# A change to a kernel

A Trainium2 kernel in raw Bass. Each change is traced through the code before it is run; then its result is given, and at the end why.

## The inputs

From the reference program:

~~~python
kernel_name = 'mk_conv_preact_d2_conv_nchw256_r4_9e6244'
_drawn_inputs = setup_inputs
def setup_inputs(seed: int=0):
    np.random.seed(seed)
    _w = jnp.asarray
    def _rec_inputs():
        import jax
        import jax.numpy as jnp
        _gk = jax.random.key(seed)
        x = -0.000125 + 0.9999 * jax.random.normal(jax.random.fold_in(_gk, 1), (2, 64, 64, 64), jnp.float32)
        return x
    x = _rec_inputs()
    def _L0_conv_setup():
        import jax, jax.numpy as jnp
        import numpy as np
        B, N, D = (2, 64, 64)
        key = jax.random.key(seed)
        ks = jax.random.split(key, 9)
        s = 1.0 / np.sqrt(D)
        return {'pair_repr': jax.random.normal(ks[0], (B, N, N, D), dtype=jnp.float32), 'Wa': jax.random.uniform(ks[1], (D, D), jnp.float32, -s, s), 'ba': jax.random.uniform(ks[2], (D,), jnp.float32, -s, s), 'Wb': jax.random.uniform(ks[3], (D, D), jnp.float32, -s, s), 'bb': jax.random.uniform(ks[4], (D,), jnp.float32, -s, s), 'Wg': jax.random.uniform(ks[5], (D, D), jnp.float32, -s, s), 'bg': jax.random.uniform(ks[6], (D,), jnp.float32, -s, s), 'Wo': jax.random.uniform(ks[7], (D, D), jnp.float32, -s, s), 'bo': jax.random.uniform(ks[8], (D,), jnp.float32, -s, s)}
    _L0_conv_all = _L0_conv_setup()
    _L0_conv_in = {k: v for k, v in _L0_conv_all.items() if k in ('Wa', 'ba', 'Wb', 'bb', 'Wg', 'bg', 'Wo', 'bo')}
    del _L0_conv_all
    def _L1_conv_setup():
        import jax, jax.numpy as jnp
        import numpy as np
        from jax import lax
        B, C, H, W = (8, 64, 32, 32)
        KS = 4
        key = jax.random.key(seed)
        x = jax.random.normal(key, (B, C, H, W), dtype=jnp.float32)
        k1 = jnp.array([1.0, 3.0, 3.0, 1.0], dtype=jnp.float32)
        k2 = jnp.outer(k1, k1)
        k2 = k2 / k2.sum() * 4.0
        filt = jnp.broadcast_to(k2[None, None, :, :], (C, 1, KS, KS)).astype(jnp.float32)
        return {'x': x, 'filt': filt}
    _L1_conv_all = _L1_conv_setup()
    _L1_conv_in = {k: v for k, v in _L1_conv_all.items() if k in ('filt',)}
    del _L1_conv_all
    return {'x': x, 'L0_conv_Wa': _L0_conv_in['Wa'], 'L0_conv_ba': _L0_conv_in['ba'], 'L0_conv_Wb': _L0_conv_in['Wb'], 'L0_conv_bb': _L0_conv_in['bb'], 'L0_conv_Wg': _L0_conv_in['Wg'], 'L0_conv_bg': _L0_conv_in['bg'], 'L0_conv_Wo': _L0_conv_in['Wo'], 'L0_conv_bo': _L0_conv_in['bo'], 'L1_conv_filt': _L1_conv_in['filt']}
def setup_inputs(seed=0):
    import zlib
    import numpy as np
    out = dict(_drawn_inputs(seed))
    spreads = {}
    factors = {}
    for name, (base, spread) in spreads.items():
        noise = np.random.default_rng([zlib.crc32(name.encode()), seed]).standard_normal(out[name].shape)
        drawn = base * np.exp(spread * noise) if base else spread * noise
        out[name] = jnp.asarray(drawn.astype(out[name].dtype))
    for name, factor in factors.items():
        out[name] = (out[name] * factor).astype(out[name].dtype)
    return out
~~~

## The kernel

This version passes the check below.

~~~python
import numpy as np
import concourse.bass as bass
from concourse import mybir
from contextlib import ExitStack
BLOCKS = 8
ROWS = 8
CHUNKS = 8
TAPS = 16
def mask_columns():
    p = np.arange(128)
    chunk = p // 16
    average = (chunk[:, None] == chunk[None, :]) / 16.0
    spread = np.full((128, 64), 1 / 16.0)
    select = chunk[:, None] == np.arange(CHUNKS)[None, :]
    last = p % BLOCKS == BLOCKS - 1
    above = (p[:, None] == p[None, :] + 1) & ~last[None, :]
    return [m.astype(np.float32) for m in (average, spread, select, np.eye(128), above, last[:, None])]
def parameter_columns(Wa, ba, Wb, bb, Wg, bg, Wo, bo, filt):
    weights = np.zeros((128, 4, 128), np.float32)
    for n, m in enumerate((Wa, Wg, Wb, Wo)):
        weights[:64, n, :64] = m
        weights[64:, n, 64:] = m
    cols = np.tile(np.stack([ba, bg], axis=1), (2, 1))
    rows = np.tile(np.concatenate([bb, bo])[None, :], (128, 1))
    taps = filt.reshape(2, CHUNKS, 2, 2, TAPS).transpose(1, 3, 0, 2, 4).reshape(16, 4 * TAPS)
    return [weights.reshape(128, 512), cols, rows, np.repeat(taps, BLOCKS, axis=0)]
def preact_pair_mix_blur(nc, x, params, out):
    fp32 = mybir.dt.float32
    ALU = mybir.AluOpType
    ACT = mybir.ActivationFunctionType
    B, C, H, D = x.shape
    WP = 2 * CHUNKS
    PAIRS = B * C // 2
    WAVES = PAIRS // WP
    CH = CHUNKS // 2
    GP = 2 * CH
    GROUPS = PAIRS // GP
    EPS = 1e-5
    x_nat = x.rearrange("b (g t) j d -> (t j) (b g) d", t=2)
    def slab_view(t, w, p2):
        b, h = divmod(w, WAVES // B)
        return t[b, h * 2 * WP:(h + 1) * 2 * WP, :, :].rearrange(
            "(c p t) (q r) d -> p c (t q) (r d)", p=2, t=2, q=BLOCKS)[p2]
    ctx = ExitStack()
    with ctx:
        def sb(name, shape):
            return ctx.enter_context(nc.sbuf_tensor(name, shape, fp32))
        def pb(name, shape):
            return ctx.enter_context(nc.psum_tensor(name, shape, fp32))
        def sem(name):
            return ctx.enter_context(nc.semaphore(name))
        par = sb("par", [128, params.shape[1]])
        ends = np.cumsum([0, 128, 64, CHUNKS, 128, 128, 1, 4 * 128, 2, 2 * D, 4 * TAPS]).tolist()
        average, spread, select, ident, above, last_block, wbd, bcol, brow, ftap = (
            par[:, a:b] for a, b in zip(ends, ends[1:]))
        MASKS = ends[6]
        W_A, W_G, W_B, W_O = (wbd[:, 128 * n:128 * n + 128] for n in range(4))
        bb = brow[:, 0:D].rearrange("p (n d) -> p n d", n=1)
        bo = brow[:, D:2 * D].rearrange("p (n d) -> p n d", n=1)
        ftap = ftap.rearrange("p (n a b) -> p n a b", a=4, b=4)
        own_taps = sb("own_taps", [128, 2, 2, 6])
        xs = sb("xs", [128, WAVES, 2, ROWS, D])
        xnat = sb("xnat", [128, PAIRS, D])
        xb = sb("xb", [128, WAVES, 2, ROWS, D])
        rt = sb("rt", [128, GROUPS, CH * 128])
        abd = sb("abd", [128, 2, CH, 2, 2, 64])
        bsb = sb("bsb", [128, 2, CH, 128])
        gate = sb("gate", [128, 2, CH * 128])
        zt = sb("zt", [128, WAVES, ROWS, 128])
        x1 = sb("x1", [128, WAVES, 2, ROWS + 1, D])
        y = sb("y", [128, WAVES, 2, ROWS, D])
        prod = sb("prod", [128, WAVES - 1, 2, 3, ROWS, D])
        part = sb("part", [128, 2, WAVES, 2, 2, 6])
        mv = sb("mv", [128, 2, WAVES, 2, 2])
        mean = sb("mean", [128, 2, WAVES, 2])
        dev = sb("dev", [128, 2, WAVES, 2])
        second = sb("second", [128, 2, WAVES, 2])
        veps = sb("veps", [128, 2, WAVES, 2])
        norm = sb("norm", [128, 2, WAVES, 2, 2])
        sel = sb("sel", [128, 2, WAVES, 2, CHUNKS])
        share = sb("share", [128, 2, WAVES, 2, CHUNKS])
        scal = sb("scal", [128, WAVES, 2, CHUNKS])
        coef = sb("coef", [128, WAVES, 2, 6])
        pad = sb("pad", [128, WAVES, 2])
        offs = sb("offs", [128, 2, 2])
        diag = sb("diag", [128, TAPS // 4, 128])
        half = sb("half", [128, 2 * WAVES])
        warm = sb("warm", [128, 1])
        zeros = sb("zeros", [128, 128])
        ps_t = pb("ps_t", [128, 512])
        ps_a = pb("ps_a", [128, 512])
        ps_b = pb("ps_b", [128, 512])
        ps_g = pb("ps_g", [128, 512])
        ps_ab = pb("ps_ab", [128, 512])
        ps_o = pb("ps_o", [128, 1024])
        ps_s = pb("ps_s", [128, 512])
        ps_stat = ps_s[:, 0:128]
        ps_row = ps_o[:, 0:128]
        masks_in, params_in = sem("masks_in"), sem("params_in")
        xs_in = [[sem(f"xs_in{w}_{p2}") for p2 in range(2)] for w in range(WAVES)]
        nat_in = [sem(f"nat_in{g}") for g in range(GROUPS)]
        stored = sem("stored")
        half_set, abd_zeroed = sem("half_set"), sem("abd_zeroed")
        zeros_set = sem("zeros_set")
        dve_step = sem("dve_step")
        to_stat, stat_done = sem("to_stat"), sem("stat_done")
        stat_read = sem("stat_read")
        rstd_done = sem("rstd_done")
        taps_ready, diag_ready = sem("taps_ready"), sem("diag_ready")
        xb_ready = sem("xb_ready")
        t_done, rt_ready, rt0_dve = sem("t_done"), sem("rt_ready"), sem("rt0_dve")
        a_done, abd_ready = sem("a_done"), sem("abd_ready")
        b_done, bsb_ready = sem("b_done"), sem("bsb_ready")
        g_done, gate_ready = sem("g_done"), sem("gate_ready")
        ab_done, zt_ready = sem("ab_done"), sem("zt_ready")
        o_done, x1_ready = sem("o_done"), sem("x1_ready")
        row_done, row_ready = sem("row_done"), sem("row_ready")
        coef_ready, base_ready = sem("coef_ready"), sem("base_ready")
        pool_tap = sem("pool_tap")
        y_pool, y_dve = sem("y_pool"), sem("y_dve")
        prod_ready = sem("prod_ready")
        offs_ready, last_base = sem("offs_ready"), sem("last_base")
        sum_pe, last_sum_ready = sem("sum_pe"), sem("last_sum_ready")
        block = ctx.enter_context(nc.Block())
        XJOBS = [range(0, 1), range(1, 2), range(2, WAVES)]
        X1JOB = len(XJOBS)
        STATS = [(0, 0), (0, 1), (0, 2), (1, 0), (1, 1), (1, 2), (2, 0), (2, 1), (2, 2)]
        STATS += [(X1JOB + w, step) for w in range(WAVES) for step in range(2)]
        def nth(job, step):
            return STATS.index((job, step)) + 1
        WARM = (8, 2, 2, 3)
        DVE0 = range(2, 4)
        def scalar_of(g, c, k):
            n = CH * (g % 2) + c
            return scal[:, g // 2, k, n:n + 1]
        @block.sync
        def _(sp):
            def load_slab(w):
                for p2 in range(2):
                    sp.dma_start(xs[:, w, p2, :, :].rearrange("p r d -> p (r d)"),
                                 slab_view(x, w, p2)).then_inc(xs_in[w][p2], 16)
            def load_nat(g):
                sp.dma_start(xnat[:, g * GP:(g + 1) * GP, :],
                             x_nat[:, g * GP:(g + 1) * GP, :]).then_inc(nat_in[g], 16)
            load_slab(0)
            sp.dma_start(par[:, 0:MASKS], params[:, 0:MASKS]).then_inc(masks_in, 16)
            load_nat(0)
            sp.dma_start(par[:, MASKS:], params[:, MASKS:]).then_inc(params_in, 16)
            load_slab(1)
            load_nat(1)
            load_nat(2)
            load_slab(2)
            load_slab(3)
            for g in range(3, GROUPS):
                load_nat(g)
            for w in range(WAVES):
                for p2 in range(2):
                    if w == WAVES - 2:
                        sp.wait_ge(y_pool, 2 * w + p2 + 1)
                    else:
                        sp.wait_ge(y_dve, 2 * w + p2 + 1 if w < WAVES - 2 else 2 * (w - 1) + p2 + 1)
                    sp.dma_start(slab_view(out, w, p2),
                                 y[:, w, p2, :, :].rearrange("p r d -> p (r d)")).then_inc(stored, 16)
            sp.wait_ge(stored, 16 * 2 * WAVES)
        @block.gpsimd
        def _(pool):
            nc.gpsimd.memset(half[:], -0.5).then_inc(half_set, 1)
            pool.wait_ge(half_set, 1)
            def inverse_root(job, k, ws):
                pool.wait_ge(stat_read, nth(job, 1))
                v = veps[:, k, ws.start:ws.stop, :].rearrange("p w n -> p (w n)")
                nc.gpsimd.tensor_tensor(norm[:, k, ws.start:ws.stop, 0, :], v.rearrange("p (w n) -> p w n", n=2),
                                        half[:, 0:2 * len(ws)].rearrange("p (w n) -> p w n", n=2),
                                        ALU.pow).then_inc(rstd_done, 1)
            def x1_inverse_root(w):
                inverse_root(X1JOB + w, 1, range(w, w + 1))
            def add_bo(w):
                for p2 in range(2):
                    pool.wait_ge(xs_in[w][p2], 16)
                    nc.gpsimd.tensor_tensor(xb[:, w, p2, :, :], xs[:, w, p2, :, :],
                                            bo.broadcast_to([128, ROWS, D]), ALU.add).then_inc(xb_ready, 1)
            taps_done = [0]
            def link(ins):
                taps_done[0] += 1
                ins.then_inc(pool_tap, 1)
                pool.wait_ge(pool_tap, taps_done[0])
            def right_product(w):
                pool.wait_ge(coef_ready, w + 1)
                link(nc.gpsimd.tensor_scalar(prod[:, w, 0, 0, :, 0:D - 1], x1[:, w, 0, 0:ROWS, 1:D],
                                             coef[:, w, 0, 1:2], None, ALU.mult))
            def edge_and_right(w, p2, right):
                pool.wait_ge(base_ready, 2 * w + p2 + 1)
                left, edge = y[:, w, p2, :, 0:D - 1], y[:, w, p2, :, D - 1:D]
                nc.gpsimd.tensor_scalar(edge, edge, coef[:, w, p2, 5:6], None, ALU.add)
                if right:
                    link(nc.gpsimd.tensor_tensor(left, left, prod[:, w, p2, 0, :, 0:D - 1], ALU.add))
            def below_right(w, p2, n):
                pool.wait_ge(prod_ready, n)
                left = y[:, w, p2, :, 0:D - 1]
                nc.gpsimd.tensor_tensor(left, left, prod[:, w, p2, 2, :, 0:D - 1], ALU.add).then_inc(y_pool, 1)
            def all_taps(w, p2, steps):
                n = 2 * w + 3 * p2
                if 0 in steps:
                    pool.wait_ge(prod_ready, n + 1)
                    edge_and_right(w, p2, True)
                if 1 in steps:
                    pool.wait_ge(prod_ready, n + 2)
                    link(nc.gpsimd.tensor_tensor(y[:, w, p2, :, :], y[:, w, p2, :, :], prod[:, w, p2, 1, :, :],
                                                 ALU.add))
                    below_right(w, p2, n + 3)
            inverse_root(0, 0, XJOBS[0])
            pool.wait_ge(params_in, 16)
            add_bo(0)
            pool.wait_ge(taps_ready, 1)
            for n in range(TAPS // 4):
                last = nc.gpsimd.tensor_scalar(diag[:, n, :], ident, own_taps[:, (WAVES - 1) % 2, 1, n:n + 1], None,
                                               ALU.mult)
            last.then_inc(diag_ready, 1)
            inverse_root(1, 0, XJOBS[1])
            add_bo(1)
            add_bo(2)
            inverse_root(2, 0, XJOBS[2])
            add_bo(3)
            x1_inverse_root(0)
            for w in range(WAVES - 2):
                right_product(w)
                edge_and_right(w, 0, True)
                below_right(w, 0, 2 * w + 1)
                edge_and_right(w, 1, False)
                below_right(w, 1, 2 * w + 2)
                x1_inverse_root(w + 1)
            all_taps(WAVES - 2, 0, (0, 1))
            all_taps(WAVES - 2, 1, (0,))
            x1_inverse_root(WAVES - 1)
            all_taps(WAVES - 2, 1, (1,))
        @block.scalar
        def _(act):
            act.wait_ge(half_set, 1)
            nc.scalar.activation(warm[:], half[:, 0:1], ACT.Sigmoid)
            def transposed_out(g):
                act.wait_ge(t_done, g + 1)
                job = min(g // 2, 2)
                act.wait_ge(stat_read, nth(job, 2))
                chunks = range(CH) if g > 0 else range(DVE0.start)
                for c in chunks:
                    n = slice(c * 128, c * 128 + 128)
                    last = nc.scalar.activation(rt[:, g, n], ps_t[:, n], ACT.Identity,
                                                bias=scalar_of(g, c, 1), scale=scalar_of(g, c, 0))
                last.then_inc(rt_ready, 1)
            def a_out(g):
                act.wait_ge(a_done, g + 1)
                if g >= 2:
                    act.wait_ge(ab_done, g - 1)
                src = ps_a[:].rearrange("p (c t j) -> p c t j", c=CH, t=2)
                for p2 in range(2):
                    for i2 in range(2):
                        last = nc.scalar.activation(
                            abd[64 * i2:64 * i2 + 64, g % 2, :, p2, i2, :],
                            src[64 * p2:64 * p2 + 64, :, i2, :], ACT.Identity,
                            bias=bcol[64 * p2:64 * p2 + 64, 0:1])
                last.then_inc(abd_ready, 1)
            def gate_out(g):
                act.wait_ge(g_done, g + 1)
                if g >= 2:
                    act.wait_ge(zt_ready, g - 1)
                nc.scalar.activation(gate[:, g % 2, :], ps_g[:], ACT.Sigmoid,
                                     bias=bcol[:, 1:2]).then_inc(gate_ready, 1)
            def filter_base(w, p2):
                act.wait_ge(coef_ready, w + 1)
                nc.scalar.activation(y[:, w, p2, :, :], x1[:, w, p2, 0:ROWS, :], ACT.Identity,
                                     bias=coef[:, w, p2, 4:5], scale=coef[:, w, p2, 0:1]).then_inc(base_ready, 1)
            def filter_product(w, p2, k):
                row, col = (k + 1) // 2, (k + 1) % 2
                act.wait_ge(row_ready, w + 1)
                nc.scalar.activation(prod[:, w, p2, k, :, 0:D - col], x1[:, w, p2, row:row + ROWS, col:D], ACT.Copy,
                                     scale=coef[:, w, p2, k + 1:k + 2]).then_inc(prod_ready, 1)
            transposed_out(0)
            act.wait_ge(params_in, 16)
            act.wait_ge(abd_zeroed, 1)
            for g in range(GROUPS):
                a_out(g)
                if g + 1 < GROUPS:
                    transposed_out(g + 1)
                if g % 2 == 0 and g >= 4:
                    for p2 in range(2):
                        filter_base(g // 2 - 2, p2)
                gate_out(g)
                if g % 2 == 0 and g >= 4:
                    for p2 in range(2):
                        filter_product(g // 2 - 2, p2, 2)
            w = WAVES - 2
            filter_base(w, 0)
            filter_product(w, 0, 0)
            filter_base(w, 1)
            filter_product(w, 0, 1)
            filter_product(w, 0, 2)
            filter_product(w, 1, 0)
            filter_product(w, 1, 1)
            last = WAVES - 1
            act.wait_ge(offs_ready, 1)
            nc.scalar.activation(y[:, last, 0, :, :], x1[:, last, 0, 0:ROWS, :], ACT.Identity,
                                 bias=offs[:, 0, 0:1], scale=own_taps[:, last % 2, 0, 0:1]).then_inc(last_base, 1)
            filter_product(w, 1, 2)
            act.wait_ge(sum_pe, 1)
            nc.scalar.activation(y[:, last, 1, :, :], ps_a[:].rearrange("p (r d) -> p r d", d=D), ACT.Identity,
                                 bias=offs[:, 1, 0:1]).then_inc(last_sum_ready, 1)
        @block.vector
        def _(dve):
            steps = [0]
            def link(ins):
                steps[0] += 1
                ins.then_inc(dve_step, 1)
                dve.wait_ge(dve_step, steps[0])
            def product_done(job, step):
                dve.wait_ge(stat_done, nth(job, step))
            def partition_stats(k, ws, halves):
                for w in ws:
                    for p2 in range(2):
                        last = nc.vector.bn_aggr(
                            mv[:, k, w, p2, :], part[:, k, w, p2, 0:halves, :].rearrange("p a b -> p (a b)"))
                last.then_inc(to_stat, 1)
            def group_stats(job, k, ws):
                s = slice(ws.start, ws.stop)
                n = 2 * len(ws)
                ps = ps_stat[:, 0:n].rearrange("p (w n) -> p w n", n=2)
                product_done(job, 0)
                nc.vector.tensor_copy(mean[:, k, s, :], ps).then_inc(stat_read, 1)
                dve.wait_ge(stat_read, nth(job, 0))
                if job == X1JOB + WAVES - 1:
                    nc.vector.scalar_tensor_tensor(
                        offs[:], mean[:, 1, WAVES - 1, :].rearrange("p (n o) -> p n o", o=1).broadcast_to([128, 2, 2]),
                        -1.0, own_taps[:, (WAVES - 1) % 2, :, 4:6], ALU.mult, ALU.mult).then_inc(offs_ready, 1)
                link(nc.vector.tensor_tensor(dev[:, k, s, :], mv[:, k, s, :, 0], mean[:, k, s, :], ALU.subtract))
                link(nc.vector.tensor_tensor(dev[:, k, s, :], dev[:, k, s, :], dev[:, k, s, :], ALU.mult))
                nc.vector.tensor_tensor(second[:, k, s, :], dev[:, k, s, :], mv[:, k, s, :, 1],
                                        ALU.add).then_inc(to_stat, 1)
            def group_variance(job, k, ws):
                s = slice(ws.start, ws.stop)
                product_done(job, 1)
                nc.vector.tensor_scalar_add(veps[:, k, s, :],
                                            ps_stat[:, 0:2 * len(ws)].rearrange("p (w n) -> p w n", n=2),
                                            EPS).then_inc(stat_read, 1)
            def minus_mean_rstd(job, k, ws):
                s = slice(ws.start, ws.stop)
                dve.wait_ge(rstd_done, job + 1)
                link(nc.vector.scalar_tensor_tensor(norm[:, k, s, 1, :], mean[:, k, s, :], -1.0, norm[:, k, s, 0, :],
                                                    ALU.mult, ALU.mult))
            def x_stats(w):
                for p2 in range(2):
                    dve.wait_ge(xs_in[w][p2], 16)
                    last = nc.vector.bn_stats(part[:, 0, w, p2, 0, :], xs[:, w, p2, :, :].rearrange("p r d -> p (r d)"))
                link(last)
            def x_shares(job):
                for p2 in range(2):
                    for w in XJOBS[job]:
                        nc.vector.tensor_copy(share[:, p2, w, 0, :], select)
                        last = nc.vector.tensor_scalar(share[:, p2, w, 1, :], select, mean[:, 0, w, p2:p2 + 1], -1.0,
                                                       ALU.mult, ALU.mult)
                link(last)
            def x_scalars(job):
                ws = XJOBS[job]
                dve.wait_ge(rstd_done, job + 1)
                for w in ws:
                    last = nc.vector.tensor_tensor(
                        sel[:, :, w, :, :].rearrange("p n k c -> p n (k c)"),
                        share[:, :, w, :, :].rearrange("p n k c -> p n (k c)"),
                        norm[:, 0, w, 0, :].rearrange("p (n o) -> p n o", o=1).broadcast_to([128, 2, 2 * CHUNKS]),
                        ALU.mult)
                last.then_inc(to_stat, 1)
            def scalars_out(job):
                ws = XJOBS[job]
                product_done(job, 2)
                n = len(ws) * 2 * CHUNKS
                nc.vector.tensor_copy(scal[:, ws.start:ws.stop, :, :].rearrange("p w k c -> p (w k c)"),
                                      ps_stat[:, 0:n]).then_inc(stat_read, 1)
            def b_out(g):
                dve.wait_ge(b_done, g + 1)
                if g >= 2:
                    dve.wait_ge(ab_done, g - 1)
                nc.vector.tensor_tensor(
                    bsb[:, g % 2, :, :].rearrange("p c (t l) -> p (c t) l", t=2),
                    ps_b[:].rearrange("p (n l) -> p n l", l=D),
                    bb.broadcast_to([128, GP, D]), ALU.add).then_inc(bsb_ready, 1)
            def z_out(g):
                dve.wait_ge(gate_ready, g + 1)
                dve.wait_ge(ab_done, g + 1)
                nc.vector.tensor_tensor(
                    zt[:, g // 2, :, 64 * (g % 2):64 * (g % 2 + 1)].rearrange("p r n -> p n r"),
                    ps_ab[:].rearrange("p (n r) -> p n r", r=ROWS),
                    gate[:, g % 2, :].rearrange("p (n r) -> p n r", r=ROWS), ALU.mult).then_inc(zt_ready, 1)
            def x1_out(w, n):
                dve.wait_ge(o_done, 2 * w + n + 1)
                if n == 0:
                    dve.wait_ge(xb_ready, 2 * w + 2)
                rows = slice(n * ROWS // 2, (n + 1) * ROWS // 2)
                nc.vector.tensor_tensor(
                    x1[:, w, :, rows, :].rearrange("p n r d -> p r n d"),
                    ps_o[:, 512 * n:512 * n + 512].rearrange("p (r n d) -> p r n d", n=2, d=D),
                    xb[:, w, :, rows, :].rearrange("p n r d -> p r n d"), ALU.add).then_inc(x1_ready, 1)
            def x1_stats(w, n, p2):
                if p2 == 0:
                    dve.wait_ge(x1_ready, 2 * w + n + 1)
                last = nc.vector.bn_stats(
                    part[:, 1, w, p2, n, :],
                    x1[:, w, p2, n * ROWS // 2:(n + 1) * ROWS // 2, :].rearrange("p r d -> p (r d)"))
                if n == 1 and p2 == 1:
                    link(last)
                    partition_stats(1, range(w, w + 1), 2)
            def x1_mean(w):
                group_stats(X1JOB + w, 1, range(w, w + 1))
                link(nc.vector.tensor_scalar(pad[:, w, :], mean[:, 1, w, :], last_block, None, ALU.mult))
                dve.wait_ge(row_done, w + 1)
                nc.vector.tensor_tensor(
                    x1[:, w, :, ROWS, :], ps_row.rearrange("p (n d) -> p n d", d=D),
                    pad[:, w, :].rearrange("p (n o) -> p n o", o=1).broadcast_to([128, 2, D]),
                    ALU.add).then_inc(row_ready, 1)
            def x1_variance(w):
                group_variance(X1JOB + w, 1, range(w, w + 1))
            def filter_coefs(w):
                minus_mean_rstd(X1JOB + w, 1, range(w, w + 1))
                h = w % 2
                for k, cols in ((1, slice(4, 6)), (0, slice(0, 4))):
                    n = cols.stop - cols.start
                    last = nc.vector.tensor_tensor(
                        coef[:, w, :, cols], own_taps[:, h, :, cols],
                        norm[:, 1, w, k, :].rearrange("p (n o) -> p n o", o=1).broadcast_to([128, 2, n]), ALU.mult)
                link(last)
                nc.vector.tensor_scalar_add(coef[:, w, :, 0:1], coef[:, w, :, 0:1], 1.0).then_inc(coef_ready, 1)
            def filter_rest(w, p2, k):
                dve.wait_ge(y_pool, 2 * w + p2 + 1)
                yw = y[:, w, p2, :, :]
                if k == 0:
                    left = yw[:, :, 0:D - 1]
                    link(nc.vector.scalar_tensor_tensor(left, x1[:, w, p2, 0:ROWS, 1:D], coef[:, w, p2, 1:2], left,
                                                        ALU.mult, ALU.add))
                else:
                    nc.vector.scalar_tensor_tensor(yw, x1[:, w, p2, 1:ROWS + 1, :], coef[:, w, p2, 2:3], yw, ALU.mult,
                                                   ALU.add).then_inc(y_dve, 1)
            def last_taps():
                w = WAVES - 1
                yw, f = y[:, w, 0, :, :], own_taps[:, w % 2, 0, :]
                left, edge = yw[:, :, 0:D - 1], yw[:, :, D - 1:D]
                here, below = x1[:, w, 0, 0:ROWS, :], x1[:, w, 0, 1:ROWS + 1, :]
                dve.wait_ge(last_base, 1)
                nc.vector.tensor_scalar(edge, edge, offs[:, 0, 1:2], None, ALU.add)
                link(nc.vector.scalar_tensor_tensor(left, here[:, :, 1:D], f[:, 1:2], left, ALU.mult, ALU.add))
                link(nc.vector.scalar_tensor_tensor(yw, below, f[:, 2:3], yw, ALU.mult, ALU.add))
                link(nc.vector.scalar_tensor_tensor(left, below[:, :, 1:D], f[:, 3:4], left, ALU.mult, ALU.add))
            def last_filter(p2):
                w = WAVES - 1
                yw = y[:, w, p2, :, :]
                dve.wait_ge(rstd_done, X1JOB + w + 1)
                nc.vector.scalar_tensor_tensor(yw, yw, norm[:, 1, w, 0, p2:p2 + 1], x1[:, w, p2, 0:ROWS, :],
                                               ALU.mult, ALU.add).then_inc(y_dve, 1)
            nc.vector.memset(zeros[:], 0.0).then_inc(zeros_set, 1)
            for r in range(2):
                nc.vector.memset(abd[0:64, r, :, :, 1, :], 0.0)
                last = nc.vector.memset(abd[64:128, r, :, :, 0, :], 0.0)
            last.then_inc(abd_zeroed, 1)
            x_stats(0)
            partition_stats(0, XJOBS[0], 1)
            group_stats(0, 0, XJOBS[0])
            dve.wait_ge(masks_in, 16)
            x_shares(0)
            group_variance(0, 0, XJOBS[0])
            dve.wait_ge(params_in, 16)
            taps = own_taps[:].rearrange("p h n k -> p (h n) k")
            nc.vector.tensor_copy(taps[:, :, 0:4].rearrange("p n (a b) -> p n a b", b=2), ftap[:, :, 1:4:2, 1:4:2])
            nc.vector.tensor_reduce(taps[:, :, 4], ftap[:, :, 1:4:2, 1:4:2], mybir.AxisListType.XY, ALU.add)
            link(nc.vector.tensor_reduce(taps[:, :, 5], ftap[:, :, 1:4:2, 3:4], mybir.AxisListType.XY, ALU.add))
            nc.vector.tensor_scalar(taps[:, :, 5:6], taps[:, :, 5:6], -1.0, None, ALU.mult).then_inc(taps_ready, 1)
            dve.wait_ge(taps_ready, 1)
            x_scalars(0)
            scalars_out(0)
            dve.wait_ge(stat_read, nth(0, 2))
            dve.wait_ge(t_done, 1)
            for c in DVE0:
                last = nc.vector.tensor_scalar(rt[:, 0, c * 128:c * 128 + 128], ps_ab[:, c * 128:c * 128 + 128],
                                               scalar_of(0, c, 0), scalar_of(0, c, 1), ALU.mult, ALU.add)
            last.then_inc(rt0_dve, 1)
            x_stats(1)
            partition_stats(0, XJOBS[1], 1)
            for g in range(GROUPS):
                if g == 0:
                    group_stats(1, 0, XJOBS[1])
                elif g == 1:
                    scalars_out(1)
                elif g == 2:
                    group_stats(2, 0, XJOBS[2])
                    x_shares(2)
                elif g == 3:
                    scalars_out(2)
                w = g // 2 - 1
                if g >= 2 and g % 2 == 0:
                    x1_out(w, 0)
                    x1_stats(w, 0, 0)
                    x1_stats(w, 0, 1)
                elif g >= 2:
                    x1_mean(w)
                b_out(g)
                if g == 0:
                    group_variance(1, 0, XJOBS[1])
                    x_shares(1)
                    x_stats(2)
                    x_scalars(1)
                    x_stats(3)
                elif g == 1:
                    partition_stats(0, XJOBS[2], 1)
                elif g == 2:
                    group_variance(2, 0, XJOBS[2])
                if g >= 2 and g % 2 == 0:
                    x1_out(w, 1)
                    if g == 2:
                        x_scalars(2)
                    x1_stats(w, 1, 0)
                    x1_stats(w, 1, 1)
                elif g >= 2:
                    x1_variance(w)
                    if w >= 1:
                        filter_rest(w - 1, 0, 1)
                    filter_coefs(w)
                z_out(g)
                if g >= 2 and g % 2 == 1 and w >= 1:
                    filter_rest(w - 1, 1, 0)
                    filter_rest(w - 1, 1, 1)
            last = WAVES - 1
            x1_out(last, 0)
            x1_stats(last, 0, 0)
            x1_out(last, 1)
            x1_stats(last, 0, 1)
            x1_stats(last, 1, 0)
            x1_stats(last, 1, 1)
            x1_mean(last)
            x1_variance(last)
            dve.wait_ge(offs_ready, 1)
            last_taps()
            last_filter(0)
            dve.wait_ge(last_sum_ready, 1)
            edge = y[:, last, 1, :, D - 1:D]
            link(nc.vector.tensor_scalar(edge, edge, offs[:, 1, 1:2], None, ALU.add))
            last_filter(1)
        @block.tensor
        def _(pe):
            def idle_products(n):
                for _ in range(n):
                    nc.tensor.matmul(ps_g[:, 0:128], zeros[:],
                                     zeros[:], start=True, stop=True)
            def stat_product(job, step):
                pe.wait_ge(to_stat, nth(job, step))
                if nth(job, step) > 1:
                    pe.wait_ge(stat_read, nth(job, step) - 1)
                ws = XJOBS[job] if job < X1JOB else range(job - X1JOB, job - X1JOB + 1)
                k, s, n = int(job >= X1JOB), slice(ws.start, ws.stop), 2 * len(ws)
                if step < 2:
                    operand = mv[:, k, s, :, 0] if step == 0 else second[:, k, s, :]
                    nc.tensor.matmul(ps_stat[:, 0:n], average, operand, start=True, stop=True).then_inc(stat_done, 1)
                else:
                    for p2 in range(2):
                        last = nc.tensor.matmul(ps_stat[64 * p2:64 * p2 + 64, 0:n * CHUNKS], spread,
                                                sel[:, p2, s, :, :].rearrange("p w k c -> p (w k c)"),
                                                start=True, stop=True)
                    last.then_inc(stat_done, 1)
            def transposes(g):
                pe.wait_ge(nat_in[g], 16)
                if g >= 1:
                    pe.wait_ge(rt_ready, g)
                for c in range(CH):
                    p = g * GP + 2 * c
                    ps = ps_ab if g == 0 and c in DVE0 else ps_t
                    last = nc.tensor.transpose(ps[:, c * 128:(c + 1) * 128],
                                               xnat[:, p:p + 2, :].rearrange("p n d -> p (n d)"), ident)
                last.then_inc(t_done, 1)
            def product_a(g):
                if g == 0:
                    pe.wait_ge(rt0_dve, 1)
                pe.wait_ge(rt_ready, g + 1)
                if g >= 1:
                    pe.wait_ge(abd_ready, g)
                nc.tensor.matmul(ps_a[:], W_A, rt[:, g, :], start=True, stop=True).then_inc(a_done, 1)
            def product_b(g):
                if g >= 1:
                    pe.wait_ge(bsb_ready, g)
                for c in range(CH):
                    last = nc.tensor.matmul(ps_b[:, c * 128:(c + 1) * 128], rt[:, g, c * 128:(c + 1) * 128], W_B,
                                            start=True, stop=True)
                last.then_inc(b_done, 1)
            def product_g(g):
                if g >= 1:
                    pe.wait_ge(gate_ready, g)
                nc.tensor.matmul(ps_g[:], W_G, rt[:, g, :], start=True, stop=True).then_inc(g_done, 1)
            def product_ab(g):
                pe.wait_ge(abd_ready, g + 1)
                pe.wait_ge(bsb_ready, g + 1)
                if g >= 1:
                    pe.wait_ge(zt_ready, g)
                for c in range(CH):
                    for p2 in range(2):
                        last = nc.tensor.matmul(
                            ps_ab[64 * p2:64 * p2 + 64, c * 128:(c + 1) * 128],
                            bsb[:, g % 2, c, 64 * p2:64 * p2 + 64],
                            abd[:, g % 2, c, p2, :, :].rearrange("p t j -> p (t j)"), start=True, stop=True)
                last.then_inc(ab_done, 1)
            def product_o(w, n):
                pe.wait_ge(zt_ready, 2 * w + 2)
                if w >= 1:
                    pe.wait_ge(row_ready, w)
                for r in range(n * ROWS // 2, (n + 1) * ROWS // 2):
                    last = nc.tensor.matmul(ps_o[:, r * 128:(r + 1) * 128],
                                            zt[:, w, r, :], W_O, start=True, stop=True)
                last.then_inc(o_done, 1)
            def rows_below(w):
                pe.wait_ge(x1_ready, 2 * w + 2)
                nc.tensor.matmul(ps_row, above, x1[:, w, :, 0, :], start=True, stop=True).then_inc(row_done, 1)
            def last_sum(n):
                w = WAVES - 1
                if n == 0:
                    pe.wait_ge(diag_ready, 1)
                    pe.wait_ge(abd_ready, GROUPS)
                else:
                    pe.wait_ge(row_ready, w + 1)
                rows = x1[:, w, 1, n:n + ROWS, :]
                nc.tensor.matmul(ps_a[:], diag[:, 2 * n, :], rows.rearrange("p r d -> p (r d)"),
                                 start=(n == 0), stop=False)
                if n == 0:
                    stat_product(X1JOB + w, 0)
                ins = nc.tensor.matmul(ps_a[:].rearrange("p (r d) -> p r d", d=D)[:, :, 0:D - 1],
                                       diag[:, 2 * n + 1, :], rows[:, :, 1:D], start=False, stop=(n == 1))
                if n == 1:
                    ins.then_inc(sum_pe, 1)
            pe.wait_ge(zeros_set, 1)
            idle_products(WARM[0])
            pe.wait_ge(masks_in, 16)
            stat_product(0, 0)
            idle_products(WARM[1])
            stat_product(0, 1)
            transposes(0)
            idle_products(WARM[2])
            stat_product(0, 2)
            idle_products(WARM[3])
            pe.wait_ge(params_in, 16)
            for g in range(GROUPS):
                w = g // 2 - 1
                product_a(g)
                if g + 1 < GROUPS:
                    transposes(g + 1)
                if g == 0:
                    stat_product(1, 0)
                elif g == 1:
                    stat_product(1, 2)
                elif g == 2:
                    stat_product(2, 0)
                elif g == 3:
                    stat_product(2, 2)
                if g >= 2 and g % 2 == 0:
                    product_o(w, 0)
                elif g >= 2:
                    rows_below(w)
                    stat_product(X1JOB + w, 0)
                product_b(g)
                if g == 0:
                    stat_product(1, 1)
                elif g == 2:
                    stat_product(2, 1)
                if g >= 2 and g % 2 == 0:
                    product_o(w, 1)
                elif g >= 2:
                    stat_product(X1JOB + w, 1)
                product_g(g)
                product_ab(g)
            last = WAVES - 1
            for n in range(2):
                product_o(last, n)
            rows_below(last)
            last_sum(0)
            stat_product(X1JOB + last, 1)
            last_sum(1)
def kernel(x, L0_conv_Wa, L0_conv_ba, L0_conv_Wb, L0_conv_bb, L0_conv_Wg, L0_conv_bg, L0_conv_Wo, L0_conv_bo,
           L1_conv_filt):
    import concourse.bacc as _bacc
    from concourse.bass_utils import run_bass_kernel_spmd as _run
    given = [np.asarray(a) for a in (L0_conv_Wa, L0_conv_ba, L0_conv_Wb, L0_conv_bb, L0_conv_Wg, L0_conv_bg,
                                     L0_conv_Wo, L0_conv_bo, L1_conv_filt)]
    arrays = {
        "x": np.ascontiguousarray(x),
        "params": np.ascontiguousarray(np.concatenate(mask_columns() + parameter_columns(*given), axis=1)),
    }
    nc = _bacc.Bacc("TRN2", target_bir_lowering=False, num_devices=1)
    args = [nc.dram_tensor(n, a.shape, mybir.dt.from_np(a.dtype), kind="ExternalInput").ap()
            for n, a in arrays.items()]
    out = nc.dram_tensor("out", arrays["x"].shape, mybir.dt.float32, kind="ExternalOutput").ap()
    preact_pair_mix_blur(nc, *args, out)
    return _run(nc, [arrays], core_ids=[0]).results[0]["out"]
~~~

## The check

Each version is built for the chip and then run in the instruction-level simulator with its race detector on. The run must end, and the outputs must be finite and agree with the reference within bounds. A version can fail by a data race, a semaphore race, a deadlock, NaN or inf, wrong values, a read of memory that it has not written, or a refusal by the build. The simulator fills memory that was never written with NaN and refuses most reads of bytes that still belong to an earlier tile.

## Change 1, to the kernel above

~~~diff
--- before.py
+++ after.py
@@ -70,6 +70,7 @@
         x1 = sb("x1", [128, WAVES, 2, ROWS + 1, D])
         y = sb("y", [128, WAVES, 2, ROWS, D])
         prod = sb("prod", [128, WAVES - 1, 2, 3, ROWS, D])
+        last_below = sb("last_below", [128, ROWS, D])
         part = sb("part", [128, 2, WAVES, 2, 2, 6])
         mv = sb("mv", [128, 2, WAVES, 2, 2])
         mean = sb("mean", [128, 2, WAVES, 2])
@@ -118,7 +119,7 @@
         coef_ready, base_ready = sem("coef_ready"), sem("base_ready")
         pool_tap = sem("pool_tap")
         y_pool, y_dve = sem("y_pool"), sem("y_dve")
-        prod_ready = sem("prod_ready")
+        prod_ready, edge_ready = sem("prod_ready"), sem("edge_ready")
         offs_ready, last_base = sem("offs_ready"), sem("last_base")
         sum_pe, last_sum_ready = sem("sum_pe"), sem("last_sum_ready")
         block = ctx.enter_context(nc.Block())
@@ -153,14 +154,15 @@
             load_slab(3)
             for g in range(3, GROUPS):
                 load_nat(g)
-            for w in range(WAVES):
-                for p2 in range(2):
-                    if w == WAVES - 2:
-                        sp.wait_ge(y_pool, 2 * w + p2 + 1)
-                    else:
-                        sp.wait_ge(y_dve, 2 * w + p2 + 1 if w < WAVES - 2 else 2 * (w - 1) + p2 + 1)
-                    sp.dma_start(slab_view(out, w, p2),
-                                 y[:, w, p2, :, :].rearrange("p r d -> p (r d)")).then_inc(stored, 16)
+            order = [(w, p2) for w in range(WAVES) for p2 in range(2)]
+            order[-3], order[-2] = order[-2], order[-3]
+            for w, p2 in order:
+                if w == WAVES - 2:
+                    sp.wait_ge(y_pool, 2 * w + p2 + 1)
+                else:
+                    sp.wait_ge(y_dve, 2 * w + p2 + 1 if w < WAVES - 2 else 2 * (w - 1) + p2 + 1)
+                sp.dma_start(slab_view(out, w, p2),
+                             y[:, w, p2, :, :].rearrange("p r d -> p (r d)")).then_inc(stored, 16)
             sp.wait_ge(stored, 16 * 2 * WAVES)
         @block.gpsimd
         def _(pool):
@@ -199,14 +201,17 @@
                 left = y[:, w, p2, :, 0:D - 1]
                 nc.gpsimd.tensor_tensor(left, left, prod[:, w, p2, 2, :, 0:D - 1], ALU.add).then_inc(y_pool, 1)
             def all_taps(w, p2, steps):
-                n = 2 * w + 3 * p2
+                y_w, n = y[:, w, p2, :, :], 2 * w + 3 * p2
                 if 0 in steps:
+                    pool.wait_ge(base_ready, 2 * w + p2 + 1)
                     pool.wait_ge(prod_ready, n + 1)
-                    edge_and_right(w, p2, True)
+                    link(nc.gpsimd.tensor_tensor(y_w[:, :, 0:D - 1], y_w[:, :, 0:D - 1],
+                                                 prod[:, w, p2, 0, :, 0:D - 1], ALU.add))
                 if 1 in steps:
                     pool.wait_ge(prod_ready, n + 2)
-                    link(nc.gpsimd.tensor_tensor(y[:, w, p2, :, :], y[:, w, p2, :, :], prod[:, w, p2, 1, :, :],
-                                                 ALU.add))
+                    pool.wait_ge(edge_ready, p2 + 1)
+                    link(nc.gpsimd.tensor_tensor(y_w, y_w, prod[:, w, p2, 1, :, :], ALU.add))
+                if 2 in steps:
                     below_right(w, p2, n + 3)
             inverse_root(0, 0, XJOBS[0])
             pool.wait_ge(params_in, 16)
@@ -229,10 +234,10 @@
                 edge_and_right(w, 1, False)
                 below_right(w, 1, 2 * w + 2)
                 x1_inverse_root(w + 1)
-            all_taps(WAVES - 2, 0, (0, 1))
-            all_taps(WAVES - 2, 1, (0,))
+            all_taps(WAVES - 2, 0, (0, 1, 2))
+            all_taps(WAVES - 2, 1, (0, 1))
             x1_inverse_root(WAVES - 1)
-            all_taps(WAVES - 2, 1, (1,))
+            all_taps(WAVES - 2, 1, (2,))
         @block.scalar
         def _(act):
             act.wait_ge(half_set, 1)
@@ -295,12 +300,16 @@
             filter_product(w, 0, 1)
             filter_product(w, 0, 2)
             filter_product(w, 1, 0)
+            last = WAVES - 1
+            act.wait_ge(x1_ready, 2 * WAVES)
+            nc.scalar.activation(y[:, last, 0, :, :], x1[:, last, 0, 0:ROWS, :], ACT.Copy,
+                                 scale=own_taps[:, last % 2, 0, 0:1]).then_inc(last_base, 1)
             filter_product(w, 1, 1)
-            last = WAVES - 1
+            filter_product(w, 1, 2)
             act.wait_ge(offs_ready, 1)
-            nc.scalar.activation(y[:, last, 0, :, :], x1[:, last, 0, 0:ROWS, :], ACT.Identity,
-                                 bias=offs[:, 0, 0:1], scale=own_taps[:, last % 2, 0, 0:1]).then_inc(last_base, 1)
-            filter_product(w, 1, 2)
+            act.wait_ge(row_ready, WAVES)
+            nc.scalar.activation(last_below[:], x1[:, last, 0, 1:ROWS + 1, :], ACT.Identity,
+                                 bias=offs[:, 0, 0:1], scale=own_taps[:, last % 2, 0, 2:3]).then_inc(last_base, 1)
             act.wait_ge(sum_pe, 1)
             nc.scalar.activation(y[:, last, 1, :, :], ps_a[:].rearrange("p (r d) -> p r d", d=D), ACT.Identity,
                                  bias=offs[:, 1, 0:1]).then_inc(last_sum_ready, 1)
@@ -381,13 +390,16 @@
                     bsb[:, g % 2, :, :].rearrange("p c (t l) -> p (c t) l", t=2),
                     ps_b[:].rearrange("p (n l) -> p n l", l=D),
                     bb.broadcast_to([128, GP, D]), ALU.add).then_inc(bsb_ready, 1)
-            def z_out(g):
+            def z_out(g, parts=1):
                 dve.wait_ge(gate_ready, g + 1)
                 dve.wait_ge(ab_done, g + 1)
-                nc.vector.tensor_tensor(
-                    zt[:, g // 2, :, 64 * (g % 2):64 * (g % 2 + 1)].rearrange("p r n -> p n r"),
-                    ps_ab[:].rearrange("p (n r) -> p n r", r=ROWS),
-                    gate[:, g % 2, :].rearrange("p (n r) -> p n r", r=ROWS), ALU.mult).then_inc(zt_ready, 1)
+                for n in range(parts):
+                    rows = slice(n * ROWS // parts, (n + 1) * ROWS // parts)
+                    nc.vector.tensor_tensor(
+                        zt[:, g // 2, rows, 64 * (g % 2):64 * (g % 2 + 1)].rearrange("p r n -> p n r"),
+                        ps_ab[:].rearrange("p (n r) -> p n r", r=ROWS)[:, :, rows],
+                        gate[:, g % 2, :].rearrange("p (n r) -> p n r", r=ROWS)[:, :, rows],
+                        ALU.mult).then_inc(zt_ready, 1)
             def x1_out(w, n):
                 dve.wait_ge(o_done, 2 * w + n + 1)
                 if n == 0:
@@ -436,16 +448,16 @@
                 else:
                     nc.vector.scalar_tensor_tensor(yw, x1[:, w, p2, 1:ROWS + 1, :], coef[:, w, p2, 2:3], yw, ALU.mult,
                                                    ALU.add).then_inc(y_dve, 1)
-            def last_taps():
-                w = WAVES - 1
-                yw, f = y[:, w, 0, :, :], own_taps[:, w % 2, 0, :]
-                left, edge = yw[:, :, 0:D - 1], yw[:, :, D - 1:D]
-                here, below = x1[:, w, 0, 0:ROWS, :], x1[:, w, 0, 1:ROWS + 1, :]
-                dve.wait_ge(last_base, 1)
-                nc.vector.tensor_scalar(edge, edge, offs[:, 0, 1:2], None, ALU.add)
-                link(nc.vector.scalar_tensor_tensor(left, here[:, :, 1:D], f[:, 1:2], left, ALU.mult, ALU.add))
-                link(nc.vector.scalar_tensor_tensor(yw, below, f[:, 2:3], yw, ALU.mult, ALU.add))
-                link(nc.vector.scalar_tensor_tensor(left, below[:, :, 1:D], f[:, 3:4], left, ALU.mult, ALU.add))
+            def edge_correction(p2):
+                w = WAVES - 2
+                dve.wait_ge(base_ready, 2 * w + p2 + 1)
+                edge = y[:, w, p2, :, D - 1:D]
+                nc.vector.tensor_scalar(edge, edge, coef[:, w, p2, 5:6], None, ALU.add).then_inc(edge_ready, 1)
+            def last_tap(k):
+                w, row = WAVES - 1, k // 2
+                left = y[:, w, 0, :, 0:D - 1]
+                link(nc.vector.scalar_tensor_tensor(left, x1[:, w, 0, row:ROWS + row, 1:D],
+                                                    own_taps[:, w % 2, 0, k:k + 1], left, ALU.mult, ALU.add))
             def last_filter(p2):
                 w = WAVES - 1
                 yw = y[:, w, p2, :, :]
@@ -519,25 +531,32 @@
                     if w >= 1:
                         filter_rest(w - 1, 0, 1)
                     filter_coefs(w)
-                z_out(g)
+                z_out(g, 2 if g == GROUPS - 1 else 1)
                 if g >= 2 and g % 2 == 1 and w >= 1:
                     filter_rest(w - 1, 1, 0)
                     filter_rest(w - 1, 1, 1)
             last = WAVES - 1
             x1_out(last, 0)
+            edge_correction(0)
             x1_stats(last, 0, 0)
             x1_out(last, 1)
             x1_stats(last, 0, 1)
             x1_stats(last, 1, 0)
             x1_stats(last, 1, 1)
+            edge_correction(1)
+            dve.wait_ge(last_base, 1)
+            last_tap(1)
             x1_mean(last)
+            edge = y[:, last, :, :, D - 1:D]
+            nc.vector.tensor_scalar(edge[:, 0, :, :], edge[:, 0, :, :], offs[:, 0, 1:2], None, ALU.add)
             x1_variance(last)
-            dve.wait_ge(offs_ready, 1)
-            last_taps()
+            dve.wait_ge(row_ready, WAVES)
+            last_tap(3)
+            dve.wait_ge(last_base, 2)
+            link(nc.vector.tensor_tensor(y[:, last, 0, :, :], y[:, last, 0, :, :], last_below[:], ALU.add))
             last_filter(0)
             dve.wait_ge(last_sum_ready, 1)
-            edge = y[:, last, 1, :, D - 1:D]
-            link(nc.vector.tensor_scalar(edge, edge, offs[:, 1, 1:2], None, ALU.add))
+            link(nc.vector.tensor_scalar(edge[:, 1, :, :], edge[:, 1, :, :], offs[:, 1, 1:2], None, ALU.add))
             last_filter(1)
         @block.tensor
         def _(pe):
@@ -601,7 +620,7 @@
                             abd[:, g % 2, c, p2, :, :].rearrange("p t j -> p (t j)"), start=True, stop=True)
                 last.then_inc(ab_done, 1)
             def product_o(w, n):
-                pe.wait_ge(zt_ready, 2 * w + 2)
+                pe.wait_ge(zt_ready, 2 * w + 2 + (n if w == WAVES - 1 else 0))
                 if w >= 1:
                     pe.wait_ge(row_ready, w)
                 for r in range(n * ROWS // 2, (n + 1) * ROWS // 2):
@@ -611,22 +630,13 @@
             def rows_below(w):
                 pe.wait_ge(x1_ready, 2 * w + 2)
                 nc.tensor.matmul(ps_row, above, x1[:, w, :, 0, :], start=True, stop=True).then_inc(row_done, 1)
-            def last_sum(n):
-                w = WAVES - 1
-                if n == 0:
-                    pe.wait_ge(diag_ready, 1)
-                    pe.wait_ge(abd_ready, GROUPS)
-                else:
-                    pe.wait_ge(row_ready, w + 1)
-                rows = x1[:, w, 1, n:n + ROWS, :]
-                nc.tensor.matmul(ps_a[:], diag[:, 2 * n, :], rows.rearrange("p r d -> p (r d)"),
-                                 start=(n == 0), stop=False)
-                if n == 0:
-                    stat_product(X1JOB + w, 0)
-                ins = nc.tensor.matmul(ps_a[:].rearrange("p (r d) -> p r d", d=D)[:, :, 0:D - 1],
-                                       diag[:, 2 * n + 1, :], rows[:, :, 1:D], start=False, stop=(n == 1))
-                if n == 1:
-                    ins.then_inc(sum_pe, 1)
+            def last_sum(k, rows):
+                w, row, col = WAVES - 1, k // 2, k % 2
+                n = rows.stop - rows.start
+                out_rows = ps_a[:].rearrange("p (r d) -> p r d", d=D)[:, rows.start:rows.stop, 0:D - col]
+                in_rows = x1[:, w, 1, rows.start + row:rows.stop + row, col:D]
+                return nc.tensor.matmul(out_rows, diag[:, k, :], in_rows, start=(k == 0),
+                                        stop=(k == 3 and rows.stop == ROWS))
             pe.wait_ge(zeros_set, 1)
             idle_products(WARM[0])
             pe.wait_ge(masks_in, 16)
@@ -671,9 +681,17 @@
             for n in range(2):
                 product_o(last, n)
             rows_below(last)
-            last_sum(0)
+            pe.wait_ge(diag_ready, 1)
+            pe.wait_ge(abd_ready, GROUPS)
+            last_sum(0, range(0, ROWS))
+            stat_product(X1JOB + last, 0)
+            last_sum(1, range(0, ROWS))
             stat_product(X1JOB + last, 1)
-            last_sum(1)
+            last_sum(2, range(0, ROWS - 1))
+            last_sum(3, range(0, ROWS - 1))
+            pe.wait_ge(row_ready, WAVES)
+            last_sum(2, range(ROWS - 1, ROWS))
+            last_sum(3, range(ROWS - 1, ROWS)).then_inc(sum_pe, 1)
 def kernel(x, L0_conv_Wa, L0_conv_ba, L0_conv_Wb, L0_conv_bb, L0_conv_Wg, L0_conv_bg, L0_conv_Wo, L0_conv_bo,
            L1_conv_filt):
     import concourse.bacc as _bacc
~~~

### Trace

1. Hunks in order.
 - New SBUF `last_below` [128, 8, 64] fp32; new semaphore `edge_ready`.
 - Store loop becomes a list `order` with entries -3 and -2 swapped.
 - Pool `all_taps`: edge work dropped, an `edge_ready` wait added, a third step split off; the calls change.
 - ACT tail: wave 3 half 0 base becomes a `Copy` on `x1_ready`; new write of `last_below`; `last_base` now reaches 2.
 - DVE: `z_out` takes `parts`; `last_taps` is replaced by `edge_correction`, `last_tap` and an add; the tail is reordered.
 - PE: `product_o` waits differ for wave 3; `last_sum` is cut by tap and by rows.

2. Constants: x is (2,64,64,64), so PAIRS=64, WP=16, WAVES=4, CH=4, GP=8, GROUPS=8, X1JOB=3. `last_below` costs 2048 bytes. Large tensors: six of 16384 give 98304; x1 18432, prod 36864, abd 8192, bsb and gate 8192, diag 2048, zeros 512, par 4652. That is 177196, and small ones add under 4 KiB. With the new buffer about 183 KB is used, against the roughly 208 KiB that the Trainium skill's SBUF page gives as usable. Space is no issue.

3. Stores. The order ends (2,0), (3,0), (2,1), (3,1). The waits are `y_pool`>=5, `y_dve`>=5, `y_pool`>=6, `y_dve`>=6. `filter_rest` increments `y_dve` four times (waves 0 and 1), and `last_filter` twice. `y_pool` gets 2 per wave, 6 in all. Every value names the right tile, and eight stores still make 128 on `stored`.

4. Does Pool read prod or y of wave 2 too early? ACT's `prod_ready` counts 4 before the tail, then (0,0)=5, (0,1)=6, (0,2)=7, (1,0)=8, (1,1)=9, (1,2)=10. Pool has n=4 and waits 5, 6, 7; then n=7 and waits 8, 9, 10. The y base is guarded by `base_ready`>=5 or 6, which replaces the wait inside `edge_and_right`. In steps 0 and 1 each write of y is linked, so `below_right` reads finished data, also after the intervening `x1_inverse_root`.

5. The edge column of wave 2 now has two engines near it. DVE: `edge = y[:, w, p2, :, D - 1:D]` after `base_ready`>=5 or 6. Pool step 0 touches columns 0 to 62, DVE column 63: disjoint 4-byte elements, though interleaved. Pool's full-width add comes after `pool.wait_ge(edge_ready, p2 + 1)`, with DVE incrementing 1 then 2. Would a detector working on bounding ranges object? In the passing code x1_mean writes row 8 of both halves, a span covering half 1's rows 0..7, while PE's matmul of `rows[:, :, 1:D]` with n=0 reads those rows unordered. So strided sets must be told apart. `coef[..., 5:6]` came from DVE's linked `filter_coefs(2)`. The store of (2,0) sees the edge through Pool's wait.

6. `z_out(7, 2)`. Part 0 covers rows 0..3, part 1 rows 4..7; both sides are [128, 64, 4]. `zt_ready` ends at 9. `product_o(3,0)` waits 8 and reads zt rows 0..3; `product_o(3,1)` waits 9 and reads 4..7. Other waits on it stop at 7 (`product_ab`), 6 (`gate_out`) and 6 (`product_o(2)`), all before the extra increment matters. While DVE reads `ps_ab` for part 1, PE writes the first bank of `ps_o`, a different bank. That bank's earlier reader is closed by `row_ready`>=3.

7. ACT tail. `act.wait_ge(x1_ready, 2 * WAVES)` is 8, reached by `x1_out(3,1)`. It reads x1[3,0,0:8]; DVE later writes only row 8. own_taps was finished by DVE long before, and the queue is strict FIFO, so `x1_ready` from DVE covers it. `Copy` with a per-partition scale is the form already in `filter_product`. The `last_below` write waits `offs_ready` and `row_ready`>=4, so row 8 and offs exist. Shapes are [128,8,64] on both sides, and ACT is the only writer.

8. DVE tail: `last_base`>=1, then `last_tap(1)` on columns 0..62, linked. `x1_mean(3)` follows, then the edge add reading `offs[:, 0, 1:2]` with the `offs_ready` wait removed. Can that read be stale? The vector page warns that DRAIN does not protect a same-engine read-after-write. But after the offs instruction come `link(dev)` twice and `link(pad)`, each waiting for the completion of a later DVE instruction, and then `row_ready` production. In FIFO order a later completion implies the offs write is done. Not stale.

9. The edge add itself is unlinked; its next reader is the full add with `last_below`. Between them stands `last_tap(3)`, which links after it and touches only columns 0..62. That covers it. `last_tap(3)` has row=1 and reads x1[3,0,1:9,1:64] after `row_ready`>=4. The full add waits `last_base`>=2, is linked, and then `last_filter(0)` runs.

10. Values of half 0: tap0·here + tap1·right + offs1 on the edge + tap3·below-right + (tap2·below + offs0). These are exactly the old terms in another order; only rounding moves. Both `last_base` increments come from ACT, in order.

11. PE `last_sum`, bank `ps_a`. k=0 with start=True writes all 512 columns, setting their bits after clearing the bank. k=1 adds columns 0..62 of 8 rows. k=2 and k=3 over rows 0..6 read x1[3,1,1:8], so row 8 is not needed. After `row_ready`>=4, k=2 and k=3 for row 7 read x1[3,1,8]. Each output row gets each tap exactly once, and `diag[:, k, :]` matches the old 2n and 2n+1. `stat_product` in between uses `ps_s`, another bank, so its start does not clear these bits. Does stop on row 7 alone matter? By the PSUM page `last_mm` has no effect, and the old final stop also left column 63 out. `abd_ready`>=8 and `diag_ready` are still waited before k=0; `rows_below` gives `x1_ready`>=8. `sum_pe` rides on the last matmul.

12. Is there a cycle in the tails? DVE gives `x1_ready` 8, then waits `base_ready` 6 and `last_base` 1. ACT needs `coef_ready` 3, `row_ready` 3 and `x1_ready` 8 for these: all earlier. DVE then waits for PE's stat product and `row_done` 4; PE needs `to_stat` from `x1_stats`, `diag_ready` and `abd_ready`, all given. Pool's `rstd_done` 7 needs `prod_ready` 9 and `edge_ready` 2; ACT reaches 9 right after the first `last_base`. The second stat product needs `to_stat` from `group_stats`, and PE's final `row_ready` 4 comes from `x1_mean`. ACT's wait for `sum_pe` follows the second `last_base`. Every edge points backwards.

13. Forecast: no fault is found. The riskiest new access is Pool's left-column add beside DVE's edge column in y of wave 2; it is disjoint by columns, and the later overlap is closed by `pool.wait_ge(edge_ready, p2 + 1)`. Next comes the offs read without its semaphore, closed by the links in `group_stats`. The version should pass.

Verdict before the run: it passes the check (chance of passing: 91 in 100).

### Result

The version passed the check.

## Why change 1 passed

A near version failed with a data race:

~~~text
RaceCondition: Single-core race (core 0)
READ(x1) without proper synchronization with prior op WRITE(x1) which is DVE instruction #163, but this READ is only synchronized with DVE instructions through #162.
Prior Instruction I-640 : DVE TensorTensor wait:S[row_done]>=4 out=[dt.float32@x1_set+3968:[[4608, 128], [576, 2], [1, 64]]] in=[dt.float32@ps_o_set:[[1024, 128], [1, 128]], dt.float32@pad_set+6:[[8, 128], [1, 2], [0, 64]]] op=AluOpType.add  update:S[row_ready]++1
[cut]
~~~

From that version to this one:

~~~diff
--- before.py
+++ after.py
@@ -551,4 +551,5 @@
             nc.vector.tensor_scalar(edge[:, 0, :, :], edge[:, 0, :, :], offs[:, 0, 1:2], None, ALU.add)
             x1_variance(last)
+            dve.wait_ge(row_ready, WAVES)
             last_tap(3)
             dve.wait_ge(last_base, 2)
~~~

The easiest place to break is row 8 of x1 in wave 3. `x1_mean(last)` writes `x1[:, w, :, ROWS, :]` with an increment of `row_ready` and no link. `last_tap(3)` has `row = k // 2` = 1, so it reads rows 1 to 8 on the same engine. After that write the DVE queue has only an unlinked edge add and `x1_variance(last)`, which waits on `stat_done` from PE. Neither observes the write's completion.

In the starting kernel the linked first tap in `last_taps` stood after the row write and before the first read of `below`. The change moves that tap ahead of `x1_mean(last)`. Its place is taken by `dve.wait_ge(row_ready, WAVES)`: `row_ready` reaches 4 only with the wave 3 write.

The near version lacks only that line. Its message gives the write as DVE #163, `update:S[row_ready]++1`, and says the read is synchronized only through #162. The reader is not printed; it is likely `last_tap(3)`. The rule, from the message and the one-line repair, is that program order on DVE does not order a read after a write; a completion must be waited for.

The vector page agrees that DRAIN does not secure such a read, but says one intervening DVE op removed the staleness in its measurements. Two stand here, so harm on a chip is unclear (not run).

The trace in hindsight. The forecast was right. Step 9 held the deciding fact: `last_tap(3)` reads "after `row_ready`>=4". It did not say that this wait is the sole order between the row 8 write and its read on DVE, and step 13 ranked the Pool and DVE edge columns as riskiest instead.

The result settles the doubt of step 5, since the checker accepted the interleaved columns, and that of step 8: it accepted the `offs` read ordered by the later links. It also bears out the split stop flags of step 11 in the simulator. None of this settles a chip run.

To carry over. When a linked instruction is moved ahead of an unlinked write on the same DVE queue, check which completion wait still stands between that write and its next DVE reader; here only the wait on `row_ready` did.
